# A change to a kernel

A Trainium2 kernel in Tile. Each change is traced through the code before it is run; then its result is given, and at the end why.

## The inputs

The reference program's inputs, by name, type and shape:

~~~text
L0_attn_hidden_states: float32 [8, 512, 128]
L0_attn_Wq: float32 [128, 128]
L0_attn_Wk: float32 [128, 128]
L0_attn_Wv: float32 [128, 128]
L0_attn_Wg: float32 [128, 128]
L0_attn_Wo: float32 [128, 128]
L0_attn_lepe_w: float32 [128, 1, 5]
L0_attn_lepe_b: float32 [128]
L0_ffn_shared_gate: float32 [256, 128]
L0_ffn_shared_up: float32 [256, 128]
L0_ffn_shared_down: float32 [128, 256]
L0_ffn_gate_w: float32 [8, 128, 256]
L0_ffn_up_w: float32 [8, 128, 256]
L0_ffn_down_w: float32 [8, 256, 128]
L0_ffn_router_w: float32 [8, 128]
L0_ffn_routing_bias: float32 [8]
~~~

## The kernel

This version passes the check below. Parts that the changes do not touch are left out, as marked.

~~~python
from contextlib import ExitStack
import concourse.bass as bass
import concourse.tile as tile
from concourse import mybir
from concourse.masks import make_identity
from concourse._compat import with_exitstack
F32 = mybir.dt.float32
AF = mybir.ActivationFunctionType
ALU = mybir.AluOpType
AX = mybir.AxisListType
PSUM = bass.MemoryType.PSUM
P = 128
NB = 8
S = 512
C = S // P
D = 128
H = 8
DK = D // H
KL = 5
PAD = KL // 2
E = 8
I = 256
NI = I // P
EPS = 1e-5
VW = D + H
NG = 2
GB = NB // NG
GC = GB * C
GT = GC * P
# ... lines 30 to 35 stand in the diff
    tc: tile.TileContext,
    x: bass.AP,
    wq: bass.AP,
    wkv: bass.AP,
    wg: bass.AP,
    wo: bass.AP,
    lepe_w: bass.AP,
    lepe_b: bass.AP,
    sh_gate: bass.AP,
    sh_up: bass.AP,
    sh_down: bass.AP,
    gate_w: bass.AP,
    up_w: bass.AP,
    down_w: bass.AP,
    router_w: bass.AP,
    router_b: bass.AP,
    rope_f: bass.AP,
    rope_t: bass.AP,
    head_mask: bass.AP,
    before: bass.AP,
    out: bass.AP,
):
    nc = tc.nc
    I32 = mybir.dt.int32
# ... lines 60 to 73 stand in the diff
    rw_sb = const.tile([P, E], F32, tag="rw", name="rw_sb")
    rb_sb = const.tile([P, E], F32, tag="rb", name="rb_sb")
    sgw = const.tile([P, I], F32, tag="sgw", name="sgw")
    suw = const.tile([P, I], F32, tag="suw", name="suw")
    sdw = const.tile([P, NI, D], F32, tag="sdw", name="sdw")
    load_x(0)
    nc.scalar.dma_start(rw_sb, router_w)
    nc.scalar.dma_start(rb_sb, router_b.partition_broadcast(P))
    nc.scalar.dma_start(sgw, sh_gate)
    nc.scalar.dma_start(suw, sh_up)
    nc.scalar.dma_start(sdw, sh_down.rearrange("(k p) d -> p k d", p=P))
    for b in range(1, NB):
        load_x(b)
    wx = const.tile([P, E, EW], F32, tag="wx", name="wx")
    nc.sync.dma_start(wx[:, :, 0:I], gate_w.rearrange("e p i -> p e i"))
    nc.sync.dma_start(wx[:, :, I : 2 * I], up_w.rearrange("e p i -> p e i"))
    for k in range(NI):
        nc.sync.dma_start(
            wx[:, :, 2 * I + k * D : 2 * I + (k + 1) * D],
            down_w[:, k * P : (k + 1) * P, :].rearrange("e p d -> p e d"),
        )
    wxf = wx.rearrange("p e w -> p (e w)")
    wq_sb = const.tile([P, D], F32, tag="wq", name="wq_sb")
    wqr_sb = const.tile([P, D], F32, tag="wqr", name="wqr_sb")
    wkv_sb = const.tile([P, 2 * D], F32, tag="wkv", name="wkv_sb")
    wg_sb = const.tile([P, D], F32, tag="wg", name="wg_sb")
    wo_sb = const.tile([P, D], F32, tag="wo", name="wo_sb")
    lw_sb = const.tile([P, KL], F32, tag="lw", name="lw_sb")
    lb_sb = const.tile([P, 1], F32, tag="lb", name="lb_sb")
    ropef_sb = const.tile([P, 2, S], F32, tag="ropef", name="ropef_sb")
    ropet_sb = const.tile([P, 2, C, DK], F32, tag="ropet", name="ropet_sb")
    hmask_sb = const.tile([P, VW], F32, tag="hmask", name="hmask_sb")
    before_sb = const.tile([P, E, E], F32, tag="before", name="before_sb")
    for dst, src in (
        (before_sb, before.rearrange("p (e j) -> p e j", e=E)),
        (wkv_sb, wkv), (wq_sb, wq), (wg_sb, wg), (wo_sb, wo), (lw_sb, lepe_w), (lb_sb, lepe_b),
        (ropet_sb, rope_t), (ropef_sb, rope_f), (hmask_sb, head_mask),
    ):
        nc.sync.dma_start(dst, src)
    ident = const.tile([P, P], F32, tag="ident", name="ident")
    make_identity(nc, ident)
    ones = const.tile([P, P], F32, tag="ones", name="ones")
    nc.gpsimd.memset(ones, 1.0)
    neghalf = const.tile([P, C], F32, tag="neghalf", name="neghalf")
    nc.gpsimd.memset(neghalf, -0.5)
    ahead = const.tile([P, P], F32, tag="ahead", name="ahead")
    nc.gpsimd.memset(ahead, -1.0)
    nc.gpsimd.affine_select(
        out=ahead, in_=ahead, pattern=[[-1, P]], base=0, channel_multiplier=1,
        compare_op=ALU.is_ge, fill=0.0,
    )
    F16 = mybir.dt.float16
    def iota(name, shape, pattern, base=0, channel=0, dt=F32):
        t = const.tile(shape, dt, tag=name, name=name)
        nc.gpsimd.iota(
            t, pattern=pattern, base=base, channel_multiplier=channel,
            allow_small_or_imprecise_dtypes=True,
        )
        return t
    place = iota("place", [P, P], [[1, P]], dt=F16)
    tiles = iota("tiles", [P, NT], [[1, NT]], dt=F16)
    starts = iota("starts", [P, NT], [[P, NT]])
    token = iota("token", [P, K2, GC], [[0, K2], [P, GC]], channel=1, dt=F16)
    first = iota("first", [P, E, GC], [[-1, E], [0, GC]], base=E)
# ... lines 138 to 208 stand in the diff
        def t3(name):
            return rt.tile(shape, F32, tag=name, name=f"{name}_{u}")
        def t2(name, n=GC, bufs=1, dt=F32):
            return rt.tile([P, n], dt, tag=name, name=f"{name}_{u}", bufs=bufs)
        def over_e(t):
# ... lines 214 to 638 stand in the diff
    fr = np.arange(S, dtype=np.float32)[:, None] * inv.astype(np.float32)[None, :]
    cos = np.cos(np.concatenate([fr, fr], axis=-1)).astype(np.float32)
    sin = np.sin(np.concatenate([-fr, fr], axis=-1)).astype(np.float32)
    rope_f = np.stack([np.tile(cos.T, (H, 1)), np.tile(sin.T, (H, 1))], axis=1)
    rope_t = np.stack(
        [t.reshape(C, P, DK).transpose(1, 0, 2) for t in (cos, sin)], axis=1
    )
    head = np.arange(D) // DK
    scale = np.float32(DK ** -0.5)
    mask = np.concatenate(
        [head[:, None] == head[None, :], head[:, None] == np.arange(H)[None, :]], axis=1
    ).astype(np.float32) * scale
    lower = (np.arange(E)[None, :] < np.arange(E)[:, None]).astype(np.float32).reshape(1, E * E)
    before = np.tile(lower, (P, 1))
    return {"rope_f": rope_f, "rope_t": rope_t, "head_mask": mask, "before": before}
def kernel(**inputs):
    import numpy as _np
    import concourse.bacc as _bacc
    import concourse.tile as _tile
    from concourse import mybir as _mybir
    from concourse.bass_utils import run_bass_kernel_spmd as _run
    a = {k: _np.asarray(v) for k, v in inputs.items()}
    at, ff = "L0_attn_", "L0_ffn_"
    given = {
        "x": a[at + "hidden_states"],
        "wq": a[at + "Wq"].T,
        "wkv": _np.concatenate([a[at + "Wk"].T, a[at + "Wv"].T], axis=1),
        "wg": a[at + "Wg"].T,
        "wo": a[at + "Wo"].T,
        "lepe_w": a[at + "lepe_w"].reshape(D, KL),
        "lepe_b": a[at + "lepe_b"].reshape(D, 1),
        "sh_gate": a[ff + "shared_gate"].T,
        "sh_up": a[ff + "shared_up"].T,
        "sh_down": a[ff + "shared_down"].T,
        "gate_w": a[ff + "gate_w"],
        "up_w": a[ff + "up_w"],
        "down_w": a[ff + "down_w"],
        "router_w": a[ff + "router_w"].T,
        "router_b": a[ff + "routing_bias"],
        **_shape_constants(),
    }
    nc = _bacc.Bacc("TRN2", target_bir_lowering=False, num_devices=1)
    arrays, args = {}, []
    for name, v in given.items():
        v = _np.ascontiguousarray(v)
        arrays[f"in_{name}_dram"] = v
        args.append(
            nc.dram_tensor(
                f"in_{name}_dram", v.shape, _mybir.dt.from_np(v.dtype), kind="ExternalInput"
            ).ap()
        )
    args.append(
        nc.dram_tensor("out_0_dram", (NB, S, D), _mybir.dt.float32, kind="ExternalOutput").ap()
    )
    with _tile.TileContext(nc) as tc:
# ... lines 694 to 696 left out
~~~

## The check

Each version is built for the chip and then run in the instruction-level simulator with its race detector on. The run must end, and the outputs must be finite and agree with the reference within bounds. A version can fail by a data race, a semaphore race, a deadlock, NaN or inf, wrong values, a read of memory that it has not written, or a refusal by the build. The simulator fills memory that was never written with NaN and refuses most reads of bytes that still belong to an earlier tile. Tile gives a tile its slot at its first write; tiles of one tag take their slots in the order in which the code first writes them, while other ready work may be reordered; a deadlock over slots is found when the kernel is built.

## Change 1, to the kernel above

~~~diff
--- before.py
+++ after.py
@@ -30,6 +30,138 @@
 K2 = 2
 NT = K2 * GC + E - 1
 EW = 2 * I + NI * D
+class Order:
+    def __init__(self):
+        self.t = {"PE": 0.0, "DVE": 0.0, "ACT": 0.0, "POOL": 0.0, "SP": 0.0}
+        self.ready, self.used, self.rings, self.open = {}, {}, {}, set()
+        self.mark = 0.0
+        self.table = None
+    def ring(self, tag, pool, bufs, shape):
+        self.rings[tag] = [pool, bufs, shape, []]
+    def free_at(self, tag):
+        _, bufs, _, names = self.rings[tag]
+        if len(names) < bufs:
+            return 0.0
+        old = names[-bufs]
+        if old in self.open:
+            return None
+        return max(self.used.get(old, 0.0), self.ready.get(old, 0.0))
+    def take(self, tag, name):
+        pool, bufs, shape, names = self.rings[tag]
+        at = self.free_at(tag)
+        assert at is not None, (tag, name)
+        t = pool.tile(shape, F32, tag=tag, name=name)
+        names.append(t.tensor.name)
+        self.open.add(t.tensor.name)
+        self.used[t.tensor.name] = at
+        return t
+    def free(self, *tiles):
+        for t in tiles:
+            self.open.remove(t.tensor.name)
+    def note(self, eng, op, a, k):
+        aps = [v for v in list(a) + list(k.values()) if isinstance(v, bass.AP)]
+        out, ins = aps[0], aps[1:]
+        if k.get("out") is not None:
+            out = k["out"]
+            ins = [v for v in aps if v is not out]
+        for v in k.values():
+            if isinstance(v, bass.IndirectOffsetOnAxis):
+                ins.append(v.ap)
+        n = 1
+        for d in out.shape[1:]:
+            n *= d
+        lag = 0.15
+        if eng == "PE":
+            if op == "transpose":
+                cost = 0.125
+            elif ins[0].dtype != F32:
+                cost = 0.08
+            else:
+                cost = max(0.25, 0.00168 * n)
+        elif op == "dma_start":
+            cost, lag = 0.08, 2.2
+        elif op == "indirect_dma_start":
+            cost, lag = 1.25, 1.6
+        elif eng == "DVE":
+            cost = 0.13 + 0.00105 * n
+            if op == "bn_stats":
+                cost = 0.2
+            elif op == "bn_aggr":
+                cost = 0.08
+            elif op == "scalar_tensor_tensor":
+                cost += 0.08
+            elif op == "tensor_reduce":
+                cost = 0.36 if ins[0].shape[-1] > 1 else 0.25
+        elif eng == "ACT":
+            cost = 0.16 + 0.00083 * n
+            f = a[2] if op == "activation" and len(a) > 2 else None
+            if f in (AF.Silu, AF.Sigmoid) and f != self.table:
+                cost += 1.3
+                self.table = f
+        else:
+            cost = 1.03 if op == "tensor_tensor" else 0.2
+        start = self.t[eng]
+        for v in ins:
+            start = max(start, self.ready.get(v.tensor.name, 0.0))
+        o = out.tensor.name
+        start = max(start, self.used.get(o, 0.0))
+        end = start + cost
+        self.t[eng] = end
+        self.ready[o] = max(self.ready.get(o, 0.0), end + lag)
+        for v in ins:
+            nm = v.tensor.name
+            self.used[nm] = max(self.used.get(nm, 0.0), end + 0.1)
+        self.mark = max(self.mark, end + lag)
+class Eng:
+    def __init__(self, order, engine, name):
+        self.order, self.engine, self.name = order, engine, name
+    def __getattr__(self, op):
+        f = getattr(self.engine, op)
+        def call(*a, **k):
+            r = f(*a, **k)
+            self.order.note(self.name, op, a, k)
+            return r
+        return call
+class Want:
+    def __init__(self, *tags, on=(), gate=None, mark=True, queue=None):
+        self.tags, self.on, self.gate, self.mark, self.queue = tags, on, gate, mark, queue
+class Lane:
+    def __init__(self, rank, gen):
+        self.rank, self.gen, self.want, self.marked = rank, gen, Want(), 0.0
+    def at(self, order):
+        w = self.want
+        if w.gate is not None and not w.gate():
+            return None
+        t = self.marked if w.mark else 0.0
+        for tag in w.tags:
+            f = order.free_at(tag)
+            if f is None:
+                return None
+            t = max(t, f)
+        for v in w.on:
+            t = max(t, order.ready.get(v.tensor.name, 0.0))
+        if w.queue:
+            t = max(t, order.t[w.queue] - 2.0)
+        return t
+    def step(self, order):
+        order.mark = 0.0
+        self.want = next(self.gen, None)
+        self.marked = order.mark
+        return self.want is not None
+def run_lanes(order, lanes):
+    while lanes:
+        now = order.t["PE"]
+        best = None
+        for lane in lanes:
+            t = lane.at(order)
+            if t is None:
+                continue
+            key = (max(t, now), lane.rank)
+            if best is None or key < best[0]:
+                best = (key, lane)
+        assert best is not None
+        if not best[1].step(order):
+            lanes.remove(best[1])
 @with_exitstack
 def kernel_body(
     ctx: ExitStack,
@@ -60,14 +192,20 @@
     ctx.enter_context(tc.manual_schedule())
     const = ctx.enter_context(tc.tile_pool(name="const", bufs=1))
     keep = ctx.enter_context(tc.tile_pool(name="keep", bufs=1))
-    work = ctx.enter_context(tc.tile_pool(name="work", bufs=3))
+    work = ctx.enter_context(tc.tile_pool(name="work", bufs=1))
     rt = ctx.enter_context(tc.tile_pool(name="rt", bufs=1))
-    ex = ctx.enter_context(tc.tile_pool(name="ex", bufs=3))
     dram = ctx.enter_context(tc.tile_pool(name="dram", bufs=1, space=bass.MemoryType.DRAM))
-    ps_gu = ctx.enter_context(tc.tile_pool(name="ps_gu", bufs=2, space=PSUM))
-    ps_tr = ctx.enter_context(tc.tile_pool(name="ps_tr", bufs=2, space=PSUM))
-    ps_y = ctx.enter_context(tc.tile_pool(name="ps_y", bufs=1, space=PSUM))
-    ps_side = ctx.enter_context(tc.tile_pool(name="ps_side", bufs=3, space=PSUM))
+    od = Order()
+    pe, dve, act = Eng(od, nc.tensor, "PE"), Eng(od, nc.vector, "DVE"), Eng(od, nc.scalar, "ACT")
+    pool, sp = Eng(od, nc.gpsimd, "POOL"), Eng(od, nc.sync, "SP")
+    for tag, bufs, shape, space in (
+        ("gu", 2, [P, 2 * I], PSUM), ("tr", 2, [P, 2 * P], PSUM), ("y", 1, [P, D], PSUM),
+        ("side", 3, [P, S], PSUM), ("xg", 8, [P, D], None), ("xT", 3, [P, P], None),
+        ("sg", 3, [P, I], None), ("hh", 3, [P, I], None), ("hT", 3, [P, NI * P], None),
+        ("ys", 3, [P, D], None),
+    ):
+        kw = {"space": space} if space else {}
+        od.ring(tag, ctx.enter_context(tc.tile_pool(name=f"r_{tag}", bufs=bufs, **kw)), bufs, shape)
     xres = [const.tile([P, C, D], F32, tag=f"x{b}", name=f"x{b}") for b in range(NB)]
     def load_x(b):
         nc.sync.dma_start(xres[b], x[b].rearrange("(c p) d -> p c d", p=P))
@@ -138,71 +276,78 @@
     carry = const.tile([P, E, GC], F32, tag="carry", name="carry")
     nc.gpsimd.memset(carry, 1.0)
     nc.gpsimd.memset(carry[:, :, 0:1], 0.0)
-    wq_h = wq_sb.rearrange("p (h t d) -> p h t d", h=H, t=2)
-    wqr_h = wqr_sb.rearrange("p (h t d) -> p h t d", h=H, t=2)
-    for t in range(2):
-        nc.gpsimd.tensor_copy(wqr_h[:, :, t, :], wq_h[:, :, 1 - t, :])
     def side(name):
-        return ps_side.tile([P, S], F32, tag="side", name=name)
-    def norm(b, u, xn, xnT):
+        return od.take("side", name)
+    def swap_q():
+        wq_h = wq_sb.rearrange("p (h t d) -> p h t d", h=H, t=2)
+        wqr_h = wqr_sb.rearrange("p (h t d) -> p h t d", h=H, t=2)
+        for t in range(2):
+            dve.tensor_copy(wqr_h[:, :, t, :], wq_h[:, :, 1 - t, :])
+    def mine(bl, shape, tag, name):
+        return work.tile(shape, F32, tag=f"{tag}{bl}", name=name)
+    def norm(b, bl, u, xn, xnT):
         xb = xres[b]
-        st = work.tile([P, C, 6], F32, tag="st", name=f"st_{u}")
-        mv = work.tile([P, C, 2], F32, tag="mv", name=f"mv_{u}")
-        for c in range(C):
-            nc.vector.bn_stats(st[:, c, :], xb[:, c, :])
-        for c in range(C):
-            nc.vector.bn_aggr(mv[:, c, :], st[:, c, :])
-        ve = work.tile([P, C], F32, tag="ve", name=f"ve_{u}")
-        nc.vector.tensor_scalar_add(ve, mv[:, :, 1], EPS)
-        rstd = work.tile([P, C], F32, tag="rstd", name=f"rstd_{u}")
-        nc.gpsimd.tensor_tensor(rstd, ve, neghalf, ALU.pow)
-        yield
-        shift = work.tile([P, C], F32, tag="shift", name=f"shift_{u}")
-        nc.vector.scalar_tensor_tensor(shift, mv[:, :, 0], -1.0, rstd, ALU.mult, ALU.mult)
-        for c in range(C):
-            nc.scalar.activation(
+        st = mine(bl, [P, C, 6], "st", f"st_{u}")
+        mv = mine(bl, [P, C, 2], "mv", f"mv_{u}")
+        for c in range(C):
+            dve.bn_stats(st[:, c, :], xb[:, c, :])
+        for c in range(C):
+            dve.bn_aggr(mv[:, c, :], st[:, c, :])
+        ve = mine(bl, [P, C], "ve", f"ve_{u}")
+        dve.tensor_scalar_add(ve, mv[:, :, 1], EPS)
+        rstd = mine(bl, [P, C], "rstd", f"rstd_{u}")
+        pool.tensor_tensor(rstd, ve, neghalf, ALU.pow)
+        yield Want()
+        shift = mine(bl, [P, C], "shift", f"shift_{u}")
+        dve.scalar_tensor_tensor(shift, mv[:, :, 0], -1.0, rstd, ALU.mult, ALU.mult)
+        for c in range(C):
+            act.activation(
                 xn[:, c, :], xb[:, c, :], AF.Identity,
                 bias=shift[:, c : c + 1], scale=rstd[:, c : c + 1],
             )
-        yield
+        yield Want("side")
         pt = side(f"pxn_{u}")
         for c in range(C):
-            nc.tensor.transpose(pt[:, c * P : (c + 1) * P], xn[:, c, :], ident)
-        nc.scalar.copy(xnT, pt)
-        yield
+            pe.transpose(pt[:, c * P : (c + 1) * P], xn[:, c, :], ident)
+        act.copy(xnT, pt)
+        od.free(pt)
     class Group:
         def __init__(self, f, g):
             self.u = f"{f}_{g}"
             self.f, self.g = f, g
             u = self.u
             self.xnT = {}
+            self.prepared = 0
             self.routed = False
+            self.begun = self.done = 0
             self.pr = rt.tile([P, E, GC], F32, tag="pr", name=f"pr_{u}", bufs=2)
             self.xn_d = dram.tile([GT, D], F32, tag=f"xnd{u}", name=f"xnd_{u}")
             self.y_d = dram.tile([NT * P, D], F32, tag=f"yd{u}", name=f"yd_{u}")
+            self.shared = set()
     def prep(G, bl):
         b = G.g * GB + bl
         u = f"f{G.u}_{bl}"
         xnT = keep.tile([P, S], F32, tag="xnT", name=f"xnT_{u}", bufs=2 * GB)
+        xn = mine(bl, [P, C, D], "xn", f"xn_{u}")
+        yield from norm(b, bl, u, xn, xnT)
         G.xnT[bl] = xnT
-        xn = work.tile([P, C, D], F32, tag="xn", name=f"xn_{u}")
-        yield from norm(b, u, xn, xnT)
-        nc.sync.dma_start(
+        sp.dma_start(
             G.xn_d[bl * S : (bl + 1) * S, :].rearrange("(c p) d -> p c d", p=P), xn
         )
+        yield Want("side", on=[xnT], mark=False)
         pl = side(f"pl_{u}")
         for c in range(C):
-            nc.tensor.matmul(
+            pe.matmul(
                 pl[:, c * E : (c + 1) * E], xnT[:, c * P : (c + 1) * P], rw_sb,
                 start=True, stop=True,
             )
-        yield
-        nc.vector.tensor_tensor(
+        dve.tensor_tensor(
             G.pr[:, :, bl * C : (bl + 1) * C],
             pl[:, : C * E].rearrange("p (c e) -> p e c", e=E),
             rb_sb.unsqueeze(2).to_broadcast([P, E, C]), ALU.add,
         )
-        yield
+        od.free(pl)
+        G.prepared += 1
     def route(G):
         u = G.u
         shape = [P, E, GC]
@@ -214,425 +359,402 @@
             return t.rearrange("p e c -> p c e")
         def best(scores, name):
             m = t2(f"m{name}")
-            nc.vector.tensor_reduce(m, over_e(scores), AX.X, ALU.max)
+            dve.tensor_reduce(m, over_e(scores), AX.X, ALU.max)
             has = t3(f"has{name}")
-            nc.vector.tensor_tensor(
+            dve.tensor_tensor(
                 has, scores, m.unsqueeze(1).to_broadcast(shape), ALU.is_equal
             )
-            nc.vector.tensor_tensor(has, has, first, ALU.mult)
+            dve.tensor_tensor(has, has, first, ALU.mult)
             low = t2(f"low{name}")
-            nc.vector.tensor_reduce(low, over_e(has), AX.X, ALU.max)
-            nc.vector.tensor_tensor(
+            dve.tensor_reduce(low, over_e(has), AX.X, ALU.max)
+            dve.tensor_tensor(
                 has, has, low.unsqueeze(1).to_broadcast(shape), ALU.is_equal
             )
             return m, has
-        nc.scalar.activation(G.pr, G.pr, AF.Sigmoid)
-        yield
+        yield Want(gate=lambda: G.prepared == GB, on=[G.pr])
+        act.activation(G.pr, G.pr, AF.Sigmoid)
+        yield Want()
         m1, one1 = best(G.pr, "a")
         rest = t3("rest")
-        nc.vector.scalar_tensor_tensor(rest, one1, -2.0, G.pr, ALU.mult, ALU.add)
-        yield
+        dve.scalar_tensor_tensor(rest, one1, -2.0, G.pr, ALU.mult, ALU.add)
+        yield Want()
         m2, one2 = best(rest, "b")
         both = t3("both")
-        nc.vector.tensor_tensor(both, one1, one2, ALU.add)
+        dve.tensor_tensor(both, one1, one2, ALU.add)
+        yield Want("side")
         bothf = both.rearrange("p e c -> p (e c)")
         pc = side(f"pc_{u}")
         EC = E * GC
-        nc.tensor.matmul(pc[:, 0:EC], ahead, bothf, start=True, stop=True)
-        nc.tensor.matmul(pc[:, EC : 2 * EC], ones, bothf, start=True, stop=True)
+        pe.matmul(pc[:, 0:EC], ahead, bothf, start=True, stop=True)
+        pe.matmul(pc[:, EC : 2 * EC], ones, bothf, start=True, stop=True)
         G.w = rt.tile([P, K2, GC], F32, tag="w", name=f"w_{u}", bufs=2)
         den = t2("den")
-        nc.vector.tensor_tensor(den, m1, m2, ALU.add)
-        nc.vector.reciprocal(den, den)
+        dve.tensor_tensor(den, m1, m2, ALU.add)
+        dve.reciprocal(den, den)
         for k, m in enumerate((m1, m2)):
-            nc.vector.scalar_tensor_tensor(G.w[:, k, :], m, 0.5, den, ALU.mult, ALU.mult)
-        yield
+            dve.scalar_tensor_tensor(G.w[:, k, :], m, 0.5, den, ALU.mult, ALU.mult)
+        yield Want()
         upto = t3("upto")
-        nc.vector.tensor_tensor_scan(
+        dve.tensor_tensor_scan(
             upto.rearrange("p e c -> p (e c)"), carry.rearrange("p e c -> p (e c)"),
             pc[:, EC : 2 * EC], 0.0, ALU.mult, ALU.add,
         )
         cnt = t2("cnt", E, dt=I32)
-        nc.vector.tensor_scalar_add(cnt, upto[:, :, GC - 1], float(P - 1))
-        nc.vector.tensor_single_scalar(cnt, cnt, -P, ALU.bitwise_and)
+        dve.tensor_scalar_add(cnt, upto[:, :, GC - 1], float(P - 1))
+        dve.tensor_single_scalar(cnt, cnt, -P, ALU.bitwise_and)
         size = t2("size", E)
-        nc.vector.tensor_copy(size, cnt)
+        dve.tensor_copy(size, cnt)
         base = t2("base", E)
         prod = rt.tile([P, E, E], F32, tag="prod", name=f"prod_{u}")
-        nc.vector.tensor_tensor(
+        dve.tensor_tensor(
             prod, before_sb, size.unsqueeze(1).to_broadcast([P, E, E]), ALU.mult
         )
-        nc.vector.tensor_reduce(base, prod, AX.X, ALU.add)
-        yield
+        dve.tensor_reduce(base, prod, AX.X, ALU.add)
+        yield Want()
         at = t3("at")
-        nc.vector.tensor_tensor(at.rearrange("p e c -> p (e c)"), pc[:, 0:EC],
-                                upto.rearrange("p e c -> p (e c)"), ALU.add)
-        nc.vector.tensor_tensor(
+        dve.tensor_tensor(at.rearrange("p e c -> p (e c)"), pc[:, 0:EC],
+                          upto.rearrange("p e c -> p (e c)"), ALU.add)
+        od.free(pc)
+        dve.tensor_tensor(
             at, at, base.unsqueeze(2).to_broadcast(shape), ALU.add
         )
         slot = rt.tile([P, K2, GC], F32, tag="slot", name=f"slot_{u}")
         for k, one in enumerate((one1, one2)):
-            nc.vector.tensor_tensor(one, one, at, ALU.mult)
-            nc.vector.tensor_reduce(slot[:, k, :], over_e(one), AX.X, ALU.add)
+            dve.tensor_tensor(one, one, at, ALU.mult)
+            dve.tensor_reduce(slot[:, k, :], over_e(one), AX.X, ALU.add)
         G.slot = rt.tile([P, K2, GC], I32, tag="sloti", name=f"sloti_{u}", bufs=2)
-        nc.vector.tensor_copy(G.slot, slot)
-        yield
+        dve.tensor_copy(G.slot, slot)
+        yield Want()
         parts = rt.tile([P, 2, K2, GC], I32, tag="parts", name=f"parts_{u}")
-        nc.vector.tensor_single_scalar(parts[:, 0], G.slot, P - 1, ALU.bitwise_and)
-        nc.vector.tensor_single_scalar(parts[:, 1], G.slot, 7, ALU.arith_shift_right)
+        dve.tensor_single_scalar(parts[:, 0], G.slot, P - 1, ALU.bitwise_and)
+        dve.tensor_single_scalar(parts[:, 1], G.slot, 7, ALU.arith_shift_right)
         partf = rt.tile([P, 2, K2, GC], F16, tag="partf", name=f"partf_{u}")
-        nc.vector.tensor_copy(partf, parts)
+        dve.tensor_copy(partf, parts)
         rows = rt.tile([P, K2, GC, P], F16, tag="rows", name=f"rows_{u}")
         cols = rt.tile([P, K2, GC, NT], F16, tag="cols", name=f"cols_{u}")
-        pi = side(f"pi_{u}")
-        n = 0
-        for k in range(K2):
-            nc.vector.tensor_tensor(
-                cols[:, k], tiles.unsqueeze(1).to_broadcast([P, GC, NT]),
-                partf[:, 1, k].unsqueeze(2).to_broadcast([P, GC, NT]), ALU.is_equal,
-            )
-            nc.vector.tensor_tensor(
-                cols[:, k], cols[:, k], token[:, k].unsqueeze(2).to_broadcast([P, GC, NT]),
-                ALU.mult,
-            )
-            for h in range(2):
-                hs = slice(h * GC // 2, (h + 1) * GC // 2)
-                nc.vector.tensor_tensor(
-                    rows[:, k, hs], place.unsqueeze(1).to_broadcast([P, GC // 2, P]),
-                    partf[:, 0, k, hs].unsqueeze(2).to_broadcast([P, GC // 2, P]), ALU.is_equal,
-                )
-                yield
-                for c in range(h * GC // 2, (h + 1) * GC // 2):
-                    nc.tensor.matmul(
-                        pi[:, :NT], rows[:, k, c, :], cols[:, k, c, :],
-                        start=(n == 0), stop=(n == K2 * GC - 1),
+        QC = GC // 2
+        pi = None
+        for q in range(2 * K2 + 1):
+            if q < 2 * K2:
+                k, hs = q // 2, slice((q % 2) * QC, (q % 2 + 1) * QC)
+                dve.tensor_tensor(
+                    cols[:, k, hs], tiles.unsqueeze(1).to_broadcast([P, QC, NT]),
+                    partf[:, 1, k, hs].unsqueeze(2).to_broadcast([P, QC, NT]), ALU.is_equal,
+                )
+                dve.tensor_tensor(
+                    cols[:, k, hs], cols[:, k, hs],
+                    token[:, k, hs].unsqueeze(2).to_broadcast([P, QC, NT]), ALU.mult,
+                )
+                dve.tensor_tensor(
+                    rows[:, k, hs], place.unsqueeze(1).to_broadcast([P, QC, P]),
+                    partf[:, 0, k, hs].unsqueeze(2).to_broadcast([P, QC, P]), ALU.is_equal,
+                )
+            else:
+                ends = t2("ends", E)
+                dve.tensor_tensor(ends, base, size, ALU.add)
+                te = rt.tile([1, NT, E], F32, tag="te", name=f"te_{u}")
+                dve.tensor_tensor(
+                    te, ends[0:1].unsqueeze(1).to_broadcast([1, NT, E]),
+                    starts[0:1].unsqueeze(2).to_broadcast([1, NT, E]), ALU.is_le,
+                )
+                tn = rt.tile([1, NT], F32, tag="tn", name=f"tn_{u}")
+                dve.tensor_reduce(tn, te, AX.X, ALU.add)
+                G.te = rt.tile([1, NT], I32, tag="tei", name=f"tei_{u}", bufs=2)
+                dve.tensor_scalar(G.te, tn, float(E - 1), float(EW), ALU.min, ALU.mult)
+            if q:
+                p = q - 1
+                for c in range((p % 2) * QC, (p % 2 + 1) * QC):
+                    pe.matmul(
+                        pi[:, :NT], rows[:, p // 2, c, :], cols[:, p // 2, c, :],
+                        start=(p == 0 and c == 0), stop=(p == 2 * K2 - 1 and c == GC - 1),
                     )
-                    n += 1
-        ends = t2("ends", E)
-        nc.vector.tensor_tensor(ends, base, size, ALU.add)
-        te = rt.tile([1, NT, E], F32, tag="te", name=f"te_{u}")
-        nc.vector.tensor_tensor(
-            te, ends[0:1].unsqueeze(1).to_broadcast([1, NT, E]),
-            starts[0:1].unsqueeze(2).to_broadcast([1, NT, E]), ALU.is_le,
-        )
-        tn = rt.tile([1, NT], F32, tag="tn", name=f"tn_{u}")
-        nc.vector.tensor_reduce(tn, te, AX.X, ALU.add)
-        G.te = rt.tile([1, NT], I32, tag="tei", name=f"tei_{u}", bufs=2)
-        nc.vector.tensor_scalar(G.te, tn, float(E - 1), float(EW), ALU.min, ALU.mult)
+            if q == 0:
+                yield Want("side", mark=True)
+                pi = side(f"pi_{u}")
+            elif q < 2 * K2:
+                yield Want(mark=True)
         G.idx = rt.tile([P, NT], I32, tag="idx", name=f"idx_{u}", bufs=2)
-        nc.vector.tensor_copy(G.idx, pi[:, :NT])
+        dve.tensor_copy(G.idx, pi[:, :NT])
+        od.free(pi)
         G.routed = True
-        yield
     def act_mul(gu, pg, pu, name):
-        sg = ex.tile([P, I], F32, tag="sg", name=f"sg_{name}")
-        nc.scalar.activation(sg, pg, AF.Silu)
-        nc.vector.tensor_tensor(gu, pu, sg, ALU.mult)
-    def shared(G, bl):
+        sg = od.take("sg", f"sg_{name}")
+        act.activation(sg, pg, AF.Silu)
+        dve.tensor_tensor(gu, pu, sg, ALU.mult)
+        od.free(sg)
+    finished = []
+    def shared(G, bl, turn):
         b = G.g * GB + bl
         u = f"s{G.u}_{bl}"
+        yield Want(gate=lambda: bl in G.xnT and len(finished) >= turn - 1)
         xnT = G.xnT[bl]
-        gu = work.tile([P, NI, S], F32, tag="sgu", name=f"gu_{u}")
+        yield Want("gu", "sg", on=[xnT])
+        gu = keep.tile([P, NI, S], F32, tag="sgu", name=f"gu_{u}", bufs=2)
         for h in range(2):
             toks = slice(h * I, (h + 1) * I)
             for k in range(NI):
+                if h or k:
+                    yield Want("gu", "sg", mark=False)
                 cols = slice(k * P, (k + 1) * P)
-                ps = ps_gu.tile([P, 2 * I], F32, tag="gu", name=f"pgu_{u}_{h}_{k}")
-                nc.tensor.matmul(ps[:, 0:I], sgw[:, cols], xnT[:, toks], start=True, stop=True)
-                nc.tensor.matmul(
+                ps = od.take("gu", f"pgu_{u}_{h}_{k}")
+                pe.matmul(ps[:, 0:I], sgw[:, cols], xnT[:, toks], start=True, stop=True)
+                pe.matmul(
                     ps[:, I : 2 * I], suw[:, cols], xnT[:, toks], start=True, stop=True
                 )
                 act_mul(gu[:, k, toks], ps[:, 0:I], ps[:, I : 2 * I], f"{u}_{h}_{k}")
-                yield
+                od.free(ps)
+        yield Want("side")
         py = side(f"py_{u}")
         for c in range(C):
             cs = slice(c * P, (c + 1) * P)
             for k in range(NI):
-                nc.tensor.matmul(
+                pe.matmul(
                     py[:, cs], gu[:, k, cs], sdw[:, k, :], start=(k == 0), stop=(k == NI - 1)
                 )
-        yield
         xf = xres[b].rearrange("p c d -> p (c d)")
-        nc.vector.scalar_tensor_tensor(xf, py, 0.5, xf, ALU.mult, ALU.add)
-        yield
-    xg, xT, hh, hT, regs = {}, {}, {}, {}, {}
+        dve.scalar_tensor_tensor(xf, py, 0.5, xf, ALU.mult, ALU.add)
+        od.free(py)
+        G.shared.add(bl)
+        finished.append((G, bl))
+    regs = {}
     RB = 13
-    def gather(G, j):
-        t = ex.tile([P, D], F32, tag="xg", name=f"xg_{G.u}_{j}", bufs=8)
-        xg[G, j] = t
-        nc.gpsimd.indirect_dma_start(
-            out=t, out_offset=None, in_=G.xn_d,
+    LEAD = 6
+    def tile_lane(G, j):
+        u = f"{G.u}_{j}"
+        yield Want(
+            "xg", gate=lambda: G.routed and G.begun == j and G.begun - G.done < LEAD,
+            queue="POOL",
+        )
+        yield Want("xg", on=[G.idx, G.xn_d], queue="POOL")
+        G.begun += 1
+        xg = od.take("xg", f"xg_{u}")
+        pool.indirect_dma_start(
+            out=xg, out_offset=None, in_=G.xn_d,
             in_offset=bass.IndirectOffsetOnAxis(ap=G.idx[:, j : j + 1], axis=0),
         )
-    def turn(G, j):
-        ps = ps_tr.tile([P, 2 * P], F32, tag="tr", name=f"px_{G.u}_{j}")
-        nc.tensor.transpose(ps[:, 0:P], xg.pop((G, j)), ident)
-        t = ex.tile([P, P], F32, tag="xT", name=f"xT_{G.u}_{j}")
-        xT[G, j] = t
-        nc.scalar.copy(t, ps[:, 0:P])
-    def gate_up(G, j):
-        if j % RB == 0:
-            n = min(RB, NT - j)
+        yield Want("tr", "xT")
+        ps = od.take("tr", f"px_{u}")
+        pe.transpose(ps[:, 0:P], xg, ident)
+        xT = od.take("xT", f"xT_{u}")
+        act.copy(xT, ps[:, 0:P])
+        od.free(ps, xg)
+        yield Want("gu", "sg", "hh")
+        if (G, j) not in regs:
+            first_j = j - j % RB
+            n = min(RB, NT - first_j)
             _, got = nc.values_load_multi_w_load_instructions(
-                G.te[0:1, j : j + n], engines=[mybir.EngineType.PE], min_val=0,
+                G.te[0:1, first_j : first_j + n], engines=[mybir.EngineType.PE], min_val=0,
                 max_val=(E - 1) * EW,
                 skip_runtime_bounds_check_because="a tile's expert is clamped on the chip",
             )
             for i, r in enumerate(got):
-                regs[G, j + i] = r
-        ps = ps_gu.tile([P, 2 * I], F32, tag="gu", name=f"pgu_{G.u}_{j}")
-        nc.tensor.matmul(
-            ps, xT.pop((G, j)), wxf[:, bass.ds(regs[G, j], 2 * I)], start=True, stop=True
-        )
-        t = ex.tile([P, I], F32, tag="hh", name=f"hh_{G.u}_{j}")
-        hh[G, j] = t
-        act_mul(t, ps[:, 0:I], ps[:, I : 2 * I], f"{G.u}_{j}")
-    def turn_h(G, j):
-        ps = ps_tr.tile([P, 2 * P], F32, tag="tr", name=f"ph_{G.u}_{j}")
-        h = hh.pop((G, j))
+                regs[G, first_j + i] = r
+        ps = od.take("gu", f"pgu_{u}")
+        pe.matmul(ps, xT, wxf[:, bass.ds(regs[G, j], 2 * I)], start=True, stop=True)
+        hh = od.take("hh", f"hh_{u}")
+        act_mul(hh, ps[:, 0:I], ps[:, I : 2 * I], u)
+        od.free(ps, xT)
+        yield Want("tr", "hT")
+        ps = od.take("tr", f"ph_{u}")
         for k in range(NI):
-            nc.tensor.transpose(
-                ps[:, k * P : (k + 1) * P], h[:, k * P : (k + 1) * P], ident
-            )
-        t = ex.tile([P, NI * P], F32, tag="hT", name=f"hT_{G.u}_{j}")
-        hT[G, j] = t
-        nc.scalar.copy(t, ps)
-    def down(G, j):
-        ps = ps_y.tile([P, D], F32, tag="y", name=f"py_{G.u}_{j}")
-        h = hT.pop((G, j))
+            pe.transpose(
+                ps[:, k * P : (k + 1) * P], hh[:, k * P : (k + 1) * P], ident
+            )
+        hT = od.take("hT", f"hT_{u}")
+        act.copy(hT, ps)
+        od.free(ps, hh)
+        yield Want("y", "ys")
+        ps = od.take("y", f"py_{u}")
         for k in range(NI):
-            nc.tensor.matmul(
-                ps, h[:, k * P : (k + 1) * P],
+            pe.matmul(
+                ps, hT[:, k * P : (k + 1) * P],
                 wxf[:, bass.ds(regs[G, j] + (2 * I + k * D), D)],
                 start=(k == 0), stop=(k == NI - 1),
             )
-        y = ex.tile([P, D], F32, tag="y", name=f"y_{G.u}_{j}")
-        nc.scalar.copy(y, ps)
-        nc.sync.dma_start(G.y_d[j * P : (j + 1) * P, :], y)
+        y = od.take("ys", f"y_{u}")
+        act.copy(y, ps)
+        sp.dma_start(G.y_d[j * P : (j + 1) * P, :], y)
+        od.free(ps, hT, y)
+        G.done += 1
     def combine(G, bl):
         b = G.g * GB + bl
         u = f"{G.u}_{bl}"
-        yy = work.tile([P, C, K2, D], F32, tag="yy", name=f"yy_{u}")
-        for c in range(C):
+        yield Want(gate=lambda: G.done == NT)
+        yy = mine(bl, [P, C, K2, D], "yy", f"yy_{u}")
+        for c in range(C):
+            yield Want(on=[G.y_d], queue="POOL", mark=False)
             for k in range(K2):
                 col = bl * C + c
-                nc.gpsimd.indirect_dma_start(
+                pool.indirect_dma_start(
                     out=yy[:, c, k, :], out_offset=None, in_=G.y_d,
                     in_offset=bass.IndirectOffsetOnAxis(ap=G.slot[:, k, col : col + 1], axis=0),
                 )
-            yield
-        yield
-        yield
+        yield Want(on=[yy], gate=lambda: bl in G.shared)
         for c in range(C):
             for k in range(K2):
                 col = bl * C + c
-                nc.vector.scalar_tensor_tensor(
+                dve.scalar_tensor_tensor(
                     xres[b][:, c, :], yy[:, c, k, :], G.w[:, k, col : col + 1],
                     xres[b][:, c, :], ALU.mult, ALU.add,
                 )
-            if c % 2:
-                yield
-    def store(b):
-        nc.sync.dma_start(out[b].rearrange("(c p) d -> p c d", p=P), xres[b])
-    def attention(b):
+    def attention(b, bl):
         u = f"a{b}"
-        xnT = work.tile([P, S], F32, tag="axnT", name=f"axnT_{b}")
-        xn = work.tile([P, C, D], F32, tag="xn", name=f"xn_{u}")
-        yield from norm(b, u, xn, xnT)
-        kt = work.tile([P, C, D], F32, tag="kt", name=f"kt_{b}")
-        kx = work.tile([P, C, D], F32, tag="kx", name=f"kx_{b}")
-        vt = work.tile([P, C, VW], F32, tag="vt", name=f"vt_{b}")
-        nc.vector.memset(vt[:, :, D:VW], 1.0)
+        lies = {"o": "kx", "gT": "kt", "y": "qx"}
+        def own(shape, tag):
+            return mine(bl, shape, lies.get(tag, tag), f"{tag}_{b}")
+        xnT = own([P, S], "axnT")
+        xn = mine(bl, [P, C, D], "xn", f"xn_{u}")
+        yield from norm(b, bl, u, xn, xnT)
+        kt = own([P, C, D], "kt")
+        kx = own([P, C, D], "kx")
+        vt = own([P, C, VW], "vt")
+        dve.memset(vt[:, :, D:VW], 1.0)
         for g in range(C // 2):
+            yield Want("side", on=[xnT], mark=False)
             cs = slice(2 * g, 2 * g + 2)
-            pkv = side(f"pkv_{b}_{g}").rearrange("p (c n) -> p c n", c=2)
+            ps = side(f"pkv_{b}_{g}")
+            pkv = ps.rearrange("p (c n) -> p c n", c=2)
             for j in range(2):
                 c = 2 * g + j
-                nc.tensor.matmul(
+                pe.matmul(
                     pkv[:, j, :], xnT[:, c * P : (c + 1) * P], wkv_sb, start=True, stop=True
                 )
-            yield
-            nc.scalar.copy(vt[:, cs, 0:D], pkv[:, :, D : 2 * D])
+            act.copy(vt[:, cs, 0:D], pkv[:, :, D : 2 * D])
             k4 = pkv[:, :, 0:D].rearrange("p c (h d) -> p c h d", h=H)
             cos = ropet_sb[:, 0, cs, :].unsqueeze(2).to_broadcast([P, 2, H, DK])
             sin = ropet_sb[:, 1, cs, :].unsqueeze(2).to_broadcast([P, 2, H, DK])
             kt4 = kt[:, cs, :].rearrange("p c (h d) -> p c h d", h=H)
             kx4 = kx[:, cs, :].rearrange("p c (h d) -> p c h d", h=H)
-            nc.vector.tensor_tensor(kt4, k4, cos, ALU.mult)
+            dve.tensor_tensor(kt4, k4, cos, ALU.mult)
             lo, hi = slice(0, DK // 2), slice(DK // 2, DK)
-            nc.vector.tensor_tensor(kx4[..., lo], k4[..., hi], sin[..., lo], ALU.mult)
-            nc.vector.tensor_tensor(kx4[..., hi], k4[..., lo], sin[..., hi], ALU.mult)
+            dve.tensor_tensor(kx4[..., lo], k4[..., hi], sin[..., lo], ALU.mult)
+            dve.tensor_tensor(kx4[..., hi], k4[..., lo], sin[..., hi], ALU.mult)
+            od.free(ps)
+        dve.tensor_tensor(kt, kt, kx, ALU.add)
+        qT = own([P, S], "qT")
+        qx = own([P, S], "qx")
+        yield Want("side", mark=False)
         pq = side(f"pq_{b}")
-        nc.tensor.matmul(pq, wq_sb, xnT, start=True, stop=True)
-        yield
-        nc.vector.tensor_tensor(kt, kt, kx, ALU.add)
-        qT = work.tile([P, S], F32, tag="qT", name=f"qT_{b}")
-        qx = work.tile([P, S], F32, tag="qx", name=f"qx_{b}")
-        nc.vector.tensor_tensor(qT, pq, ropef_sb[:, 0, :], ALU.mult)
+        pe.matmul(pq, wq_sb, xnT, start=True, stop=True)
+        dve.tensor_tensor(qT, pq, ropef_sb[:, 0, :], ALU.mult)
+        od.free(pq)
+        yield Want("side", mark=False)
         pqr = side(f"pqr_{b}")
-        nc.tensor.matmul(pqr, wqr_sb, xnT, start=True, stop=True)
-        yield
-        nc.vector.tensor_tensor(qx, pqr, ropef_sb[:, 1, :], ALU.mult)
+        pe.matmul(pqr, wqr_sb, xnT, start=True, stop=True)
+        dve.tensor_tensor(qx, pqr, ropef_sb[:, 1, :], ALU.mult)
+        od.free(pqr)
+        dve.tensor_tensor(qT, qT, qx, ALU.add)
+        yield Want("side", on=[kt, vt], mark=False)
+        pkk = side(f"pkk_{b}")
+        for c in range(C):
+            pe.matmul(
+                pkk[:, :VW], kt[:, c, :], vt[:, c, :], start=(c == 0), stop=(c == C - 1)
+            )
+        kv = own([P, VW], "kv")
+        dve.tensor_tensor(kv, pkk[:, :VW], hmask_sb, ALU.mult)
+        od.free(pkk)
+        yield Want("side", mark=False)
+        pvs = side(f"pvs_{b}")
+        for c in range(C):
+            pe.matmul(
+                pvs[:, :VW], ones, vt[:, c, :], start=(c == 0), stop=(c == C - 1)
+            )
+        vs = own([P, VW], "vs")
+        act.copy(vs, pvs[:, :VW])
+        od.free(pvs)
+        yield Want("side", mark=False)
         pv = side(f"pva_{b}")
-        nc.tensor.matmul(pv, wkv_sb[:, D : 2 * D], xnT, start=True, stop=True)
-        yield
-        nc.vector.tensor_tensor(qT, qT, qx, ALU.add)
-        vp = work.tile([P, S + 2 * PAD], F32, tag="vp", name=f"vp_{b}")
-        nc.vector.memset(vp[:, 0:PAD], 0.0)
-        nc.vector.memset(vp[:, PAD + S :], 0.0)
-        nc.scalar.copy(vp[:, PAD : PAD + S], pv)
-        pkk = side(f"pkk_{b}")
-        for c in range(C):
-            nc.tensor.matmul(
-                pkk[:, :VW], kt[:, c, :], vt[:, c, :], start=(c == 0), stop=(c == C - 1)
-            )
-        yield
-        kv = work.tile([P, VW], F32, tag="kv", name=f"kv_{b}")
-        nc.vector.tensor_tensor(kv, pkk[:, :VW], hmask_sb, ALU.mult)
-        pvs = side(f"pvs_{b}")
-        for c in range(C):
-            nc.tensor.matmul(
-                pvs[:, :VW], ones, vt[:, c, :], start=(c == 0), stop=(c == C - 1)
-            )
-        y = work.tile([P, S], F32, tag="y", name=f"y_{b}")
-        nc.vector.tensor_scalar(y, vp[:, 0:S], lw_sb[:, 0:1], lb_sb, ALU.mult, ALU.add)
-        yield
-        vs = work.tile([P, VW], F32, tag="vs", name=f"vs_{b}")
-        nc.scalar.copy(vs, pvs[:, :VW])
-        nd = work.tile([P, C, VW], F32, tag="nd", name=f"nd_{b}")
+        pe.matmul(pv, wkv_sb[:, D : 2 * D], xnT, start=True, stop=True)
+        vp = own([P, S + 2 * PAD], "vp")
+        dve.memset(vp[:, 0:PAD], 0.0)
+        dve.memset(vp[:, PAD + S :], 0.0)
+        act.copy(vp[:, PAD : PAD + S], pv)
+        od.free(pv)
+        nd = own([P, C, VW], "nd")
         for g in range(C // 2):
-            pn = side(f"pn_{b}_{g}")[:, : 2 * VW].rearrange("p (c n) -> p c n", c=2)
+            yield Want("side", on=[qT, kv, vs], mark=False)
+            ps = side(f"pn_{b}_{g}")
+            pn = ps[:, : 2 * VW].rearrange("p (c n) -> p c n", c=2)
             for j in range(2):
                 c = 2 * g + j
-                nc.tensor.matmul(
+                pe.matmul(
                     pn[:, j, :], qT[:, c * P : (c + 1) * P], kv, start=True, stop=True
                 )
-            t = 1 + g
-            nc.vector.scalar_tensor_tensor(
-                y, vp[:, t : t + S], lw_sb[:, t : t + 1], y, ALU.mult, ALU.add
-            )
-            yield
-            nc.vector.tensor_tensor(
+            dve.tensor_tensor(
                 nd[:, 2 * g : 2 * g + 2, :], pn, vs.unsqueeze(1).to_broadcast([P, 2, VW]), ALU.add
             )
-        rd = work.tile([P, C, H], F32, tag="rd", name=f"rd_{b}")
-        nc.vector.reciprocal(rd, nd[:, :, D:VW])
-        o = work.tile([P, C, D], F32, tag="o", name=f"o_{b}")
-        nc.vector.tensor_tensor(
+            od.free(ps)
+        rd = own([P, C, H], "rd")
+        dve.reciprocal(rd, nd[:, :, D:VW])
+        o = own([P, C, D], "o")
+        dve.tensor_tensor(
             o.rearrange("p c (h d) -> p c h d", h=H),
             nd[:, :, 0:D].rearrange("p c (h d) -> p c h d", h=H),
             rd.unsqueeze(3).to_broadcast([P, C, H, DK]),
             ALU.mult,
         )
+        yield Want("side", mark=False)
         pg = side(f"pga_{b}")
-        nc.tensor.matmul(pg, wg_sb, xnT, start=True, stop=True)
-        yield
-        gT = work.tile([P, S], F32, tag="gT", name=f"gT_{b}")
-        nc.scalar.copy(gT, pg)
-        for t in range(3, KL):
-            nc.vector.scalar_tensor_tensor(
+        pe.matmul(pg, wg_sb, xnT, start=True, stop=True)
+        gT = own([P, S], "gT")
+        act.copy(gT, pg)
+        od.free(pg)
+        yield Want(on=[vp], mark=False)
+        y = own([P, S], "y")
+        dve.tensor_scalar(y, vp[:, 0:S], lw_sb[:, 0:1], lb_sb, ALU.mult, ALU.add)
+        for t in range(1, KL):
+            dve.scalar_tensor_tensor(
                 y, vp[:, t : t + S], lw_sb[:, t : t + 1], y, ALU.mult, ALU.add
             )
+        yield Want("side", on=[o], mark=False)
         po = side(f"po_{b}")
         for c in range(C):
-            nc.tensor.transpose(po[:, c * P : (c + 1) * P], o[:, c, :], ident)
-        yield
-        nc.vector.tensor_tensor(y, po, y, ALU.add)
-        nc.vector.tensor_tensor(y, y, gT, ALU.mult)
-        yield
+            pe.transpose(po[:, c * P : (c + 1) * P], o[:, c, :], ident)
+        dve.tensor_tensor(y, po, y, ALU.add)
+        od.free(po)
+        dve.tensor_tensor(y, y, gT, ALU.mult)
+        yield Want("side", on=[y])
         pf = side(f"pf_{b}")
         for c in range(C):
-            nc.tensor.matmul(
+            pe.matmul(
                 pf[:, c * P : (c + 1) * P], y[:, c * P : (c + 1) * P], wo_sb,
                 start=True, stop=True,
             )
-        yield
         xf = xres[b].rearrange("p c d -> p (c d)")
-        nc.vector.tensor_tensor(xf, pf, xf, ALU.add)
-        yield
+        dve.tensor_tensor(xf, pf, xf, ALU.add)
+        od.free(pf)
+        yield Want()
     groups = {(f, g): Group(f, g) for f in range(2) for g in range(NG)}
-    def in_turn(*gens):
-        for g in gens:
-            yield from g
-    def together(*gens):
-        live = list(gens)
-        while live:
-            for g in list(live):
-                if next(g, live) is live:
-                    live.remove(g)
-            yield
-    def run(gen):
-        for _ in gen:
-            pass
-    def preps(G):
-        return in_turn(*[prep(G, bl) for bl in range(GB)])
-    def shares(G):
-        return in_turn(*[shared(G, bl) for bl in range(GB)])
-    def middle(g):
-        G1, G2 = groups[0, g], groups[1, g]
-        def lane(bls):
-            for bl in bls:
-                yield from combine(G1, bl)
-                yield from attention(g * GB + bl)
-                yield from prep(G2, bl)
-        yield from together(lane(range(0, GB, 2)), lane(range(1, GB, 2)))
-        yield from route(G2)
-    def finish(G):
-        def rest(bl):
-            yield from together(combine(G, bl), shared(G, bl))
-            store(G.g * GB + bl)
-        return in_turn(*[rest(bl) for bl in range(GB)])
-    order = [groups[0, 0], groups[0, 1], groups[1, 0], groups[1, 1]]
-    seq = [(G, j) for G in order for j in range(NT)]
-    beside = {
-        order[0]: in_turn(preps(order[1]), route(order[1]), shares(order[1])),
-        order[1]: middle(0),
-        order[2]: middle(1),
-        order[3]: finish(groups[1, 0]),
-    }
-    STEPS = {order[0]: 1, order[1]: 1, order[2]: 1, order[3]: 1}
-    run(preps(order[0]))
-    run(together(route(order[0]), shares(order[0])))
-    lead = 5
-    T = len(seq)
-    def begin(n):
-        if n >= T:
-            return
-        G, j = seq[n]
-        if j == 0 and n:
-            run_until_routed(G)
-        gather(G, j)
-    def run_until_routed(G):
-        side_gen = beside[order[order.index(G) - 1]]
-        while not G.routed:
-            next(side_gen)
-    for n in range(lead):
-        begin(n)
-    turn(*seq[0])
-    turn(*seq[1])
-    gate_up(*seq[0])
-    for n in range(T + 1):
-        G = seq[min(n, T - 1)][0]
-        j = seq[min(n, T - 1)][1]
-        if j == 0 and n and n < T:
-            run(beside[order[order.index(G) - 1]])
-        gen = beside[G]
-        def slot():
-            for _ in range(STEPS[G]):
-                next(gen, None)
-        begin(n + lead)
-        if n + 2 < T:
-            turn(*seq[n + 2])
-        if n + 1 < T:
-            gate_up(*seq[n + 1])
-        if n:
-            down(*seq[n - 1])
-        slot()
-        if n < T:
-            turn_h(*seq[n])
-        slot()
-        slot()
-    run(beside[order[3]])
-    run(finish(groups[1, 1]))
+    def first_prep(g, bl):
+        yield Want(on=[xres[g * GB + bl]])
+        yield from prep(groups[0, g], bl)
+    def middle(g, bl):
+        yield from combine(groups[0, g], bl)
+        yield Want()
+        yield from attention(g * GB + bl, bl)
+        yield from prep(groups[1, g], bl)
+    def out_lane(g, bl):
+        b = g * GB + bl
+        yield from combine(groups[1, g], bl)
+        sp.dma_start(out[b].rearrange("(c p) d -> p c d", p=P), xres[b])
+    def q_lane():
+        yield Want(gate=lambda: groups[0, 0].routed)
+        swap_q()
+    lanes = [Lane(0, q_lane())]
+    for g in range(NG):
+        for f in range(2):
+            G = groups[f, g]
+            lanes.append(Lane(5 + g, route(G)))
+            for j in range(NT):
+                lanes.append(Lane(40 + 2 * (2 * f + g) + j / NT, tile_lane(G, j)))
+        for bl in range(GB):
+            lanes.append(Lane(10 + 4 * g + bl, first_prep(g, bl)))
+            lanes.append(Lane(20 + 4 * g + bl, middle(g, bl)))
+            lanes.append(Lane(60 + 4 * g + bl, out_lane(g, bl)))
+            for f in range(2):
+                lanes.append(Lane(80 + 8 * f + 4 * g + bl, shared(groups[f, g], bl, (f * NG + g) * GB + bl)))
+    run_lanes(od, lanes)
+    assert not od.open
 def _shape_constants():
     import numpy as np
     inv = (1.0 / np.float32(10000.0) ** (np.arange(0, DK, 2, dtype=np.float32) / np.float32(DK)))
~~~

### Trace

1. The hunks in order.
 - New `Order`, `Eng`, `Want`, `Lane` and `run_lanes`: a Python cost model that decides in which order the generators emit instructions. Rings hold `gu`, `tr`, `y`, `side`, `xg`, `xT`, `sg`, `hh`, `hT`, `ys`.
 - Pools: `work` goes from bufs=3 to bufs=1, `ex` and the PSUM pools become `r_*` pools.
 - `swap_q` moves the `wqr` copies from GpSimd to VectorE and later in the order.
 - `mine` makes tags such as `st0`, `mv0`, `xn0`. `norm` uses them.
 - `prep`, `route` (quarters for `rows`/`cols`), `shared` and `tile_lane` are rewritten as lanes.
 - `combine` and `attention` use per-`bl` tags, with `lies` placing o on kx, gT on kt and y on qx.
 - The driver becomes a list of lanes with ranks.

2. PSUM. 2 `gu` (512 fp32, one bank each), 2 `tr`, 1 `y` and 3 `side` make 8 banks of 8. Closed.

3. SBUF in bytes per partition. NT = 2*16+7 = 39 and EW = 768.
 - const: xres 16384, wx 24576, shared weights 3072, rw/rb 64, wq+wqr+wkv+wg+wo 3072, lw/lb 64, ropef 4096, ropet 512, hmask 544, before 256, ident/ones/ahead 1536, neghalf 32, place/tiles/starts/token 576, first/carry 1024. Total 55808.
 - keep: 8*2048 + 2*4096 = 24576.
 - work per bl: six 2048 tiles 12288, vt+nd 4352, kv+vs 1088, vp 2080, rd 128, yy 4096, small 224. That is 24256, times 4 = 97024.
 - rings: 4096+1536+3072*3+1536 = 16384.
 - rt: pr 1024, six 3-D tiles 3072, small t2 448, w 256, prod 256, slot/sloti/parts/partf 768, rows 8192, cols 2496, te 1248, tn/tei/idx 800. Total 18560.
 - Sum 212352, against about 208 KiB = 212992 in the Trainium skill's SBUF page. It fits by a few hundred bytes, with 32-byte rounding. Closed narrowly.

4. `lies`. o is 4*128*4 = 2048 bytes, as is kx. The last read of kx is `dve.tensor_tensor(kt, kt, kx, ALU.add)`, emitted before o's first write. The last read of kt is the `pkk` matmul, emitted before `act.copy(gT, pg)`. The last read of qx is `dve.tensor_tensor(qT, qT, qx, ALU.add)`, emitted before y's first write. Inside one attention lane each old tile is finished in code order before the new one. Closed within a lane.

5. `wqr_sb`: written by `swap_q` when `groups[0, 0].routed`, rank 0. It is read by `pqr` in attention, which comes after `combine(groups[0, g])`. With G00 that needs G00 done, hence routed. For g=1, tile lanes of G01 need G01 routed, which does not itself need G00. Yet G00's preps and route have lower ranks and earlier times, and all 39 tiles of G01 must finish first, so the copy is emitted far earlier. Closed in practice.

6. Rings. `take` asserts that the tile whose slot is reused is no longer open, and a lane is chosen only if `free_at` is not None. So a ring tile's last accessor is always emitted before its successor's first write. This guard covers ring tags only. `mine`, which is `work.tile(shape, F32, tag=f"{tag}{bl}", name=name)`, has none. Question: can two lanes with the same `bl` overlap on a tag that has one slot?

7. The lanes that use `bl`=0 at the start are `first_prep(0, 0)`, rank 10+4*0+0 = 10, and `first_prep(1, 0)`, rank 14. Their only guard is `yield Want(on=[xres[g * GB + bl]])`. The loads are issued by `nc.sync.dma_start(xres[b], ...)`, not through `sp`, so `order.ready` has no entry for xres and the time is 0.

8. Run `run_lanes` by hand with `now = order.t["PE"]` = 0.
 - Rank 0 steps once and stops at its gate. The route lanes at ranks 5 and 6 step once and stop at `G.prepared == GB`.
 - Rank 10 steps to `Want(on=[xres0])` with t=0, then steps again through `norm`: four bn_stats at 0.2, four bn_aggr at 0.08, giving 1.12 on DVE. `ve` ends near 1.254 and is ready at 1.404. The pow ends at 2.434, plus lag 0.15 gives 2.584. It yields `Want()` with mark=True, so its key is now (2.584, 10).
 - Ranks 11, 12 and 13 have key 0 and emit their first halves on tags 1, 2 and 3. None uses PE.
 - Rank 14 has key (0, 14), which is smaller than (2.584, 10). It steps to its xres want, t=0, and steps again. It therefore emits its first half of `norm` on `st0`, `mv0`, `ve0`, `rstd0` before rank 10 resumes.

9. What is still live from rank 10 then? `st0` has been read by its bn_aggr, and `ve0` by the pow. `mv0` has not: `dve.scalar_tensor_tensor(shift, mv[:, :, 0], -1.0, rstd, ...)` stands after the yield. `rstd0` is read by the same line and by the four activations, also after the yield.

10. The VectorE order as emitted for slot `mv0` is: bn_aggr of block 0, ..., bn_aggr of block 4 (first write of the second `mv0` tile), ..., later shift of block 0 (last read of the first `mv0` tile). The pool has one buf, so the bn_aggr of block 4 must wait for the release of the first tile, and that release depends on all its accessors, the shift included. The shift is later in the same VectorE stream.

11. Could the build move the shift ahead? Its inputs are ready once the pow ends, so a free scheduler could. The kernel however enters `ctx.enter_context(tc.manual_schedule())`, which by its name keeps the written order; its body is not printed. The change itself is built on emission order mattering: `take` refuses a slot whose holder is still open. The Trainium skill's TensorE page states that VectorE's queue is strict FIFO, so a stalled bn_aggr holds the shift behind it. The cycle is bn_aggr(block 4) -> release of mv0(block 0) -> shift(block 0) -> bn_aggr(block 4).

12. A second edge: the pow of block 4 writes `rstd0` on GpSimd while block 0's shift and activations have not read the old one. It depends on the same stalled VectorE stream. Blocks 5, 6 and 7 repeat the pattern with tags 1, 2 and 3.

13. Remaining places. In `route`, quarter q's matmuls read rows and cols written at q-1, with start at p=0,c=0 and stop at p=3,c=15. QC=8, so c runs 0..7 or 8..15, all 32 matmuls. `te` is clamped as before. GpSimd touches no PSUM. `combine` gathers only after `G.done == NT`. No value fault is found there. `route` tags with one buf carry the same unguarded overlap risk between groups.

14. Weighing: the space sum, banks and arithmetic close. The overlap on `mv0` follows from the printed ranks and costs. It occurs at the start of the kernel in the written order, so every build that keeps that order meets it first. The forecast is a slot deadlock found at build; the one way out is that the manual schedule still lets the shift move ahead.

Verdict before the run: it deadlocks (chance of passing: 13 in 100).

### Result

The version deadlocked.

~~~text
DeadlockException: Deadlock detected!
Tile mv_f0_1_0_257 (needed by I-262, InstBNStatsAggregate from kernel.py::121) is waiting for a slot of tag 'mv0' of pool 'work' (bufs=1); all of that tag's slots are held by mv_f0_0_0_193.
If the tiles on a line above must be live at the same time, raise bufs= for their tag or give some of them another tag.
  line 815, in kernel: with _tile.TileContext(nc) as tc:
~~~

## Trying a fix

Steps 8 to 10 of the trace found this: `mv_f0_1_0` of block 4 needs the one slot of tag `mv0`, held by `mv_f0_0_0` of block 0, whose shift is emitted later. Ownership must cover a whole lane, and `route`'s single-buffer tags need it too.

~~~diff
--- before.py
+++ after.py
@@ -372,5 +372,6 @@
             )
             return m, has
-        yield Want(gate=lambda: G.prepared == GB, on=[G.pr])
+        yield Want(gate=lambda: G.prepared == GB and not routing, on=[G.pr])
+        routing.add(G)
         act.activation(G.pr, G.pr, AF.Sigmoid)
         yield Want()
@@ -478,4 +479,5 @@
         od.free(pi)
         G.routed = True
+        routing.remove(G)
     def act_mul(gu, pg, pu, name):
         sg = od.take("sg", f"sg_{name}")
@@ -484,4 +486,5 @@
         od.free(sg)
     finished = []
+    busy, routing = set(), set()
     def shared(G, bl, turn):
         b = G.g * GB + bl
@@ -580,5 +583,6 @@
         b = G.g * GB + bl
         u = f"{G.u}_{bl}"
-        yield Want(gate=lambda: G.done == NT)
+        yield Want(gate=lambda: G.done == NT and bl in G.shared and bl not in busy)
+        busy.add(bl)
         yy = mine(bl, [P, C, K2, D], "yy", f"yy_{u}")
         for c in range(C):
@@ -727,6 +731,8 @@
     groups = {(f, g): Group(f, g) for f in range(2) for g in range(NG)}
     def first_prep(g, bl):
-        yield Want(on=[xres[g * GB + bl]])
+        yield Want(on=[xres[g * GB + bl]], gate=lambda: bl not in busy)
+        busy.add(bl)
         yield from prep(groups[0, g], bl)
+        busy.remove(bl)
     def middle(g, bl):
         yield from combine(groups[0, g], bl)
@@ -734,7 +740,9 @@
         yield from attention(g * GB + bl, bl)
         yield from prep(groups[1, g], bl)
+        busy.remove(bl)
     def out_lane(g, bl):
         b = g * GB + bl
         yield from combine(groups[1, g], bl)
+        busy.remove(bl)
         sp.dma_start(out[b].rearrange("(c p) d -> p c d", p=P), xres[b])
     def q_lane():
~~~

Only one lane at a time emits on the `work` tags of a `bl`, and only one route on the `rt` tags, so each successor follows its predecessor's last accessor. Testing `bl in G.shared` before ownership means that no owner waits for another lane's gate. No space is added. The risks are the margin of a few hundred bytes and the PE registers that two groups' tile lanes may hold together. The repair is more likely to pass than not. Chance of passing: 77 in 100.

The patched version passed the check.

The run confirms the owner sets for this build; the patched version was not run on a chip. It cures the fault but adds more order than needed. "Ownership must cover a whole lane" is false: `middle` could release `bl` between `combine` and `attention`. Testing `bl in G.shared` first gives up gathers beside `shared`. The `routing` hunk was not tested alone. `swap_q`, gated only on `groups[0, 0].routed`, could be gated before group 1's `pqr` too.

## Why change 1 failed

A tile's slot is taken at its first write, and a tile that waits for a slot needs every accessor of the holder. Where the order of emission is kept on an engine, a holder's last reader on that engine therefore has to be emitted before the successor's first write on the same engine. The check itself states that a slot is taken at the first write. The kept order rests on `tc.manual_schedule()`, whose body is not printed, and the message bears it out. Before the change, `work` had `bufs=3`, and `in_turn` and `together` kept at most two lanes of `norm` open at once.

On a chip. The build stops while the instructions are being ordered, so no program exists and nothing reaches a chip.

The trace in hindsight. Step 8 has false times: it leaves out the lag of 0.15 before the first `bn_aggr` and again before `ve`, so its 1.12, 1.254, 1.404, 2.434 and 2.584 should be 1.27, 1.554, 1.704, 2.734 and 2.884. The choice of lane does not change, since rank 14 still has time 0. Steps 8 to 10 decided it. The space sum recounts to 212352, leaving a few hundred bytes, and the patched version was built within it. Step 11 inferred the kept order from the name `manual_schedule`; the result settles that doubt. Step 5, "Closed in practice", rests on an estimate of lane order, and the patched version keeps `swap_q` unchanged. Step 12's `rstd0` edge is real in the code, but `mv0` is met first. Step 13's risk between groups in `route` was never shown by a run; the patched version removes it, since `not routing` admits one group at a time.

To carry over. When generators are emitted in an order chosen by a cost model, and a tag has fewer slots than lanes that may hold its tiles at once, check in the order of emission that a tile's last accessor comes before the first write of the tile that needs its slot. A gate, or the code order within one lane, guarantees this; an estimated time or a rank gives it only for the numbers at hand.
